# A change to a kernel

A Trainium2 kernel in raw Bass. Each change is traced through the code before it is run; then its result is given, and at the end why.

## The inputs

From the reference program:

~~~python
kernel_name = 'mk_macaron_d2_jaxref_r8_988ce7'
~~~

The reference program's inputs, by name, type and shape:

~~~text
L0_attn_x: float32 [4, 512, 128]
L0_attn_Wq: float32 [128, 128]
L0_attn_bq: float32 [128]
L0_attn_Wk: float32 [128, 128]
L0_attn_bk: float32 [128]
L0_attn_Wv: float32 [128, 128]
L0_attn_bv: float32 [128]
L0_attn_Wo: float32 [128, 128]
L0_attn_bo: float32 [128]
L0_attn_phase: float32 [16, 3]
L0_attn_threshold: float32 []
L0_attn_temperature: float32 []
L0_ffn_wqkv: float32 [2, 128, 1536]
L0_ffn_q_scale: float32 [2, 64]
L0_ffn_k_scale: float32 [2, 64]
L0_ffn_wo: float32 [2, 512, 128]
L0_ffn_ln_g: float32 [2, 128]
L0_ffn_ln_b: float32 [2, 128]
L0_ffn_w1: float32 [2, 128, 682]
L0_ffn_b1: float32 [2, 682]
L0_ffn_w2: float32 [2, 341, 128]
L0_ffn_b2: float32 [2, 128]
L1_attn_qkv_w: float32 [128, 384]
L1_attn_qkv_b: float32 [384]
L1_attn_qn_scale: float32 [8]
L1_attn_qn_bias: float32 [8]
L1_attn_kn_scale: float32 [8]
L1_attn_kn_bias: float32 [8]
L1_attn_ttt_gate: float32 [128, 512]
L1_attn_ttt_val: float32 [128, 512]
L1_attn_ttt_proj: float32 [512, 128]
L1_attn_proj_w: float32 [128, 128]
L1_attn_proj_b: float32 [128]
L1_ffn_ln_gamma: float32 [128]
L1_ffn_ln_beta: float32 [128]
L1_ffn_router_w: float32 [128, 8]
L1_ffn_gate_up_w: float32 [8, 128, 1024]
L1_ffn_down_w: float32 [8, 512, 128]
L1_ffn_shared_gate_up_w: float32 [128, 256]
L1_ffn_shared_down_w: float32 [128, 128]
~~~

## The kernel

This version passes the check below. Parts that the changes do not touch are left out, as marked.

~~~python
import numpy as np
import concourse.bass as bass
from concourse import mybir
from contextlib import ExitStack
F32 = mybir.dt.float32
BF16 = mybir.dt.bfloat16
F32R = mybir.dt.float32r
U32 = mybir.dt.uint32
I32 = mybir.dt.int32
ALU = mybir.AluOpType
ACT = mybir.ActivationFunctionType
AX = mybir.AxisListType
B, L, D = 4, 512, 128
P = 128
TPB = L // P
# ... lines 16 to 27 left out
A_SCALE = float(1.0 / np.sqrt(HD))
MASK_CLAMP = 40.0
MF = 6
E, F, FS = 8, 512, 128
# ... lines 32 to 35 left out
GRAD_SCALE = 2.0 / (B * L * D)
# ... lines 37 to 39 left out
XW = D + 1
# ... lines 41 to 88 left out
START = 1
CARRY = 512
def at(n, per, k=0):
    return n * per + k
def reuse(n, per, k, depth):
    return at(n, per, k - depth + 1 if k >= depth else 0)
def build(nc, I, out, stop=None):
    ctx = ExitStack()
    with ctx:
# ... lines 98 to 105 left out
        def s(name):
            name = carried[name][0] if name in carried else name
            if name not in sems:
                sems[name] = ctx.enter_context(nc.semaphore(name))
            return sems[name]
        def sb(name, shape, dt=F32):
            return ctx.enter_context(nc.sbuf_tensor(name, shape, dt))
        PS = ctx.enter_context(nc.psum_tensor("PS", [P, 8, 512], F32))
# ... lines 114 to 120 left out
        xT = sb("xT", [P, B, L])
# ... lines 122 to 124 left out
        mean_w = sb("mean_w", [P, P])
# ... lines 126 to 130 left out
        c_eps, c_tiny, c_norm, c_1e6, c_one, c_zero, c_neg = (col[:, i:i + 1] for i in range(7))
# ... lines 132 to 138 left out
        mcol = sb("mcol", [P, 2])
# ... lines 140 to 146 left out
        lnc, lnq, lnr, lnt = (sb(n, [P, L]) for n in ("ln_centered", "ln_square", "ln_rstd", "ln_scaled"))
        BIG, ARENA, ARENA_R = 12400, 31300, 22784
        with ExitStack() as plain:
            big = plain.enter_context(nc.sbuf_tensor("big", [P, BIG], F32))
            arena = plain.enter_context(nc.sbuf_tensor("arena", [P, ARENA], F32))
# ... lines 152 to 186 left out
        first_ln = {"ffn0": 0, "attn": 12, "ffn1": 16, "moe0": 28, "ttt": 32, "moe1": 36}
# ... lines 188 to 191 left out
        def ln_mean(src, bank):
            nc.tensor.matmul(PS[:, bank, :], mean_w[:], src, start=True, stop=True).then_inc(s("ln_sums"), 1)
        def ln_variance(e, bank):
            pe = nc.tensor
            pe.wait_ge(s("ln_squared"), START + e + 1)
            pe.matmul(PS[:, bank, :], mean_w[:], lnq[:], start=True, stop=True).then_inc(s("ln_sums"), 1)
# ... lines 198 to 200 left out
        def ln_square(e):
            act = nc.scalar
            act.wait_ge(s("ln_centred"), START + e + 1)
            act.activation(lnq[:], lnc[:], ACT.Square).then_inc(s("ln_squared"), 1)
        def ln_rstd(e, var_bank):
            act = nc.scalar
            act.wait_ge(s("ln_sums"), START + at(e, 2, 2))
            act.activation(lnr[:], PS[:, var_bank, :], ACT.Ln, bias=c_eps).then_inc(s("ln_rstd_step"), 1)
            act.wait_ge(s("ln_rstd_step"), START + at(e, 2, 1))
            act.activation(lnr[:], lnr[:], ACT.Exp, scale=-0.5).then_inc(s("ln_rstd_step"), 1)
# ... lines 211 to 213 left out
        def ln_centre(src, e, mean_bank):
            v = nc.vector
            v.wait_ge(s("ln_sums"), START + at(e, 2, 1))
            v.tensor_tensor(lnc[:], src, PS[:, mean_bank, :], ALU.subtract).then_inc(s("ln_centred"), 1)
        def ln_scale(e, gamma, beta, dst, free=()):
            v = nc.vector
            v.wait_ge(s("ln_rstd_step"), START + at(e, 2, 2))
            v.scalar_tensor_tensor(lnt[:], lnc[:], gamma, lnr[:], ALU.mult, ALU.mult).then_inc(s("ln_scaled_done"), 1)
            v.wait_ge(s("ln_scaled_done"), START + e + 1)
            for name, count in free:
                v.wait_ge(s(name), START + count)
            v.tensor_scalar(dst, lnt[:], beta, None, ALU.add).then_inc(s("ln_done"), 1)
# ... lines 226 to 228 left out
        def product(pe, bank, weights, hi, lo, first=True, last=True):
            w_hi, w_lo = weights
            pe.matmul(bank, w_hi, hi, start=first, stop=False)
            pe.matmul(bank, w_hi, lo, start=False, stop=False)
            return pe.matmul(bank, w_lo, hi, start=False, stop=last)
# ... lines 234 to 242 left out
        end, taken[0] = taken[0], start
# ... lines 244 to 288 left out
        def ffn_pe(pe, f):
# ... lines 290 to 297 left out
            def project(N, layer, j):
# ... lines 299 to 306 left out
                product(pe, PS[:, 5, :], w, *h).then_inc(s("proj"), 1)
                w = tuple(a[:, layer, 2 * c:2 * c + 2, :, :].rearrange("p a b c -> p (a b c)") for a in (wswap_hi, wswap_lo))
                product(pe, PS[:, 6, :], w, *h).then_inc(s("proj"), 1)
# ... lines 310 to 314 left out
            def project_values(N, layer, i):
# ... lines 316 to 320 left out
                product(pe, PS[:, i % 2, :], (h_hi[:, off:off + P], h_lo[:, off:off + P]), wqkv_hi[:, layer, 2 * INNER:],
# ... lines 322 to 376 left out
            def tail(N, layer, b, nx):
# ... lines 378 to 387 left out
                ln_mean(h2[:], 3)
                fill(3, 4)
                ln_variance(e, 4)
                fill(5, 6, 7)
                pe.wait_ge(s("ln_done"), START + e + 1)
# ... lines 393 to 403 left out
        def ffn_act(act, f):
            def enter(N, layer, b, part):
                e = e_input(f, b, part is None)
                if layer == 0 and part in (0, None):
                    ln_square(e)
                if layer == 0 and part in (1, None):
                    ln_rstd(e, 6)
                if part in (0, 1):
                    return
                if layer == 0:
                    act.wait_ge(s("ln_done"), START + e + 1)
# ... lines 415 to 418 left out
                act.activation(h_hi[64:128, WINDOW + 1:WINDOW + L], y[64:128, b, 0:L - 1], ACT.Copy).then_inc(s("h_ready"), 1)
            def project(N, layer, j):
                act.wait_ge(s("rot_cos"), START + at(N, PIECES, j + 1))
                act.wait_ge(s("qk_sums"), START + reuse(N, PIECES, j, 2))
                act.activation(t_sq[:, j % 2, :], PS[:, 5, :], ACT.Square).then_inc(s("qk_squared"), 1)
            def normalise(N, j, fresh):
# ... lines 425 to 428 left out
                act.activation(t_rn[:, j % 2, :], PS[:, 7, :], ACT.Ln, bias=c_tiny, scale=2.0 ** LS).then_inc(s("qk_log"), 1)
                act.wait_ge(s("qk_log"), START + J + 1)
                act.activation(t_rn[:, j % 2, :], t_rn[:, j % 2, :], ACT.Exp, bias=c_norm, scale=-0.5).then_inc(s("qk_rnorm"), 1)
            def project_values(N, layer, i):
                if i % 2 == 0:
# ... lines 434 to 436 left out
                    act.activation(vs[:, i // TPB, i % TPB, :], PS[:, 0, :], ACT.Copy).then_inc(s("v_act"), 1)
            def step(N, u, nx):
                if nx and u == 0:
                    enter(*nx, 0)
                if u < UNITS:
                    act.wait_ge(s("nmax_ready"), START + at(N, UNITS, u + 1))
                    act.wait_ge(s("p_normed"), START + reuse(N, UNITS, u, 2))
                    for t in range(TPB):
                        act.activation(pr[:, u % 2, t, :], PS[:, u % 2, t * P:(t + 1) * P], ACT.Exp,
                                       bias=nmax[:, u % 2, t:t + 1],
# ... lines 447 to 454 left out
                if u >= 3 and u % 2 and u <= UNITS + 1:
# ... lines 456 to 459 left out
                    act.activation(oT[:, c, :], PS[:, 4, :], ACT.Copy).then_inc(s("oT_ready"), 1)
            def tail(N, layer, b, nx):
# ... lines 462 to 468 left out
                act.activation(h2[64:128, 1:L], y[64:128, b, 0:L - 1], ACT.Copy).then_inc(s("h2_ready"), 1)
                fill(2)
                ln_square(e)
                fill(4)
                ln_rstd(e, 4)
                fill(6)
                for c, (o, n) in enumerate(HCH):
                    act.wait_ge(s("ffn_proj"), START + at(N, 6, 2 * c + 2))
                    act.wait_ge(s("hid_ready"), START + reuse(N, 3, c, 2))
                    act.activation(gl[0:n, c % 2, :], PS[0:n, 5 + c % 2, :], ACT.Gelu,
                                   bias=fcol[0:n, layer, 10 + c:11 + c]).then_inc(s("gelu_ready"), 1)
# ... lines 480 to 483 left out
            for w, hi, _ in ffn_weights():
                act.activation(hi, w, ACT.Copy).then_inc(s("weights_high"), 1)
            ffn_walk(act, f, enter, project, normalise, project_values, step, tail)
        def ffn_dve(v, f):
            def enter(N, layer, b, part):
                e = e_input(f, b, part is None)
                if layer == 0 and part in (0, None):
                    ln_centre(xT[:, b, :], e, 5)
                if part in (0, 1):
                    return
                if layer == 0:
                    ln_scale(e, c_one, c_zero, y[:, b, :])
                    v.wait_ge(s("ln_done"), START + e + 1)
# ... lines 497 to 502 left out
                v.tensor_tensor(h_lo[0:64, WINDOW:], y[0:64, b, :], h_hi[0:64, WINDOW:].bitcast(F32),
                                ALU.subtract).then_inc(s("h_ready"), 1)
                v.tensor_tensor(h_lo[64:128, WINDOW + 1:WINDOW + L], y[64:128, b, 0:L - 1],
                                h_hi[64:128, WINDOW + 1:WINDOW + L].bitcast(F32), ALU.subtract).then_inc(s("h_ready"), 1)
# ... lines 507 to 553 left out
            def tail(N, layer, b, nx):
# ... lines 555 to 559 left out
                v.tensor_tensor(y[:, b, :], y[:, b, :], PS[:, 2, :], ALU.add).then_inc(s("wo_added"), 1)
# ... lines 561 to 565 left out
                ln_centre(h2[:], e, 3)
                fill(3)
                fill(5)
                ln_scale(e, fcol[:, layer, 4:5], fcol[:, layer, 5:6], ln2)
                fill(7)
                for c, (o, n) in enumerate(HCH):
                    v.wait_ge(s("gelu_ready"), START + at(N, 3, c + 1))
                    v.scalar_tensor_tensor(hid[0:n, c, :], PS[0:n, 2 + c % 2, :], fcol[0:n, layer, 7 + c:8 + c],
                                           gl[0:n, c % 2, :], ALU.add, ALU.mult).then_inc(s("hid_ready"), 1)
                v.wait_ge(s("ffn_out"), START + at(N, 1, 1))
                v.scalar_tensor_tensor(y[:, b, :], PS[:, 4, :], fcol[:, layer, 6:7], y[:, b, :], ALU.add,
                                       ALU.add).then_inc(s("y_added"), 1)
                if layer == DEPTH - 1:
                    v.wait_ge(s("y_added"), START + at(N, 1, 1))
                    v.scalar_tensor_tensor(xT[:, b, :], y[:, b, :], 0.5, xT[:, b, :], ALU.mult, ALU.add).then_inc(s("x_ready"), 1)
            if f:
                v.wait_ge(s("ffn_loaded"), START + 80)
            for k, (w, hi, lo) in enumerate(ffn_weights()):
                v.wait_ge(s("weights_high"), START + FFN_SPLITS * f + k + 1)
                v.tensor_tensor(lo, w, hi.bitcast(F32), ALU.subtract).then_inc(s("low_by_dve"), 1)
            ffn_walk(v, f, enter, project, normalise, project_values, step, tail)
        def ffn_pool(g, f):
            def project(N, layer, j):
# ... lines 589 to 591 left out
                g.tensor_tensor(t_rot[:, j % 2, :], t_cos[:, j % 2, :], t_sin[:, j % 2, :], ALU.add).then_inc(s("qk_rotated"), 1)
# ... lines 593 to 622 left out
        def load_sync(sp):
# ... lines 624 to 627 left out
            for name, dst in (("xT", xT[:]), ("con", con[:]), ("fcol", fcol[:]), ("wqkv", wqkv), ("wswap", wswap)):
# ... lines 629 to 637 left out
            for name, dst in (("sgu", sgu), ("sdn", sdn), ("rw", rw), ("mcol", mcol)):
# ... lines 639 to 647 left out
        def load_dve(v):
# ... lines 649 to 653 left out
            v.tensor_scalar(mean_w[:], ones, 1.0 / D, None, ALU.mult).then_inc(s("consts"), 1)
# ... lines 655 to 664 left out
        def mask_factors(v):
# ... lines 666 to 676 left out
            then(v.tensor_scalar(ang[h, 3:6], phase[h, 0:3], pi / 2, None, ALU.add))
# ... lines 678 to 680 left out
            for part in (two_pi_hi, two_pi_lo):
                then(v.scalar_tensor_tensor(ang[h, 0:6], ang_f[h, 0:6], -part, ang[h, 0:6], ALU.mult, ALU.add))
            for op, bound, turn in ((ALU.is_gt, pi, -two_pi_hi), (ALU.is_lt, -pi, two_pi_hi)):
                then(v.tensor_scalar(ang_f[h, 0:6], ang[h, 0:6], bound, turn, op, ALU.mult))
                then(v.tensor_tensor(ang[h, 0:6], ang[h, 0:6], ang_f[h, 0:6], ALU.add))
# ... lines 686 to 695 left out
            angle_sum(sin_q, t, ca, s0, sa, c0, ALU.add)
            angle_sum(cos_q, t, sa, s0, ca, c0, ALU.subtract)
            angle_sum(cos_z, t, sh, s2, ch, c2, ALU.subtract)
            angle_sum(sin_z, t, ch, s2, sh, c2, ALU.add)
            angle_sum(m_k[h, 0, :], t, sa, s1, ca, c1, ALU.subtract)
            angle_sum(sin_k, t, ca, s1, sa, c1, ALU.add)
# ... lines 702 to 704 left out
            then(v.tensor_scalar(m_q[h, 5, :], sa, 0.0, phase[h, 3:4], ALU.mult, ALU.subtract))
# ... lines 706 to 711 left out
            then(v.tensor_scalar(acol[:, 4:5], acol[:, 3:4], 1e-6, -1.0, ALU.add, ALU.mult))
# ... lines 713 to 738 left out
        def attn_proj_pe(pe):
            pe.wait_ge(s("x_ready"), START + x_of("attn"))
            pe.wait_ge(s("attn_loaded"), START + 48)
            with pe.Fori(0, B) as b:
                e = b + first_ln["attn"]
                ln_pe(xT[:, b, :], e, 4, 5)
                pe.wait_ge(s("ln_done"), START + e + 1)
# ... lines 746 to 752 left out
        def attn_proj_act(act):
            act.wait_ge(s("x_ready"), START + x_of("attn"))
            with act.Fori(0, B) as b:
                e = b + first_ln["attn"]
                ln_act(e, 5)
                for i in range(2):
                    act.wait_ge(s("a_proj"), START + at(b, 3, i + 1))
                    act.wait_ge(s("a_split"), START + at(b, 10))
                    act.activation(f_qk[:, i, :], PS[:, i, :], ACT.Identity, bias=acol[:, 6:7] if i == 0 else acol[:, 1:2],
                                   scale=A_SCALE if i == 0 else 1.0).then_inc(s("a_biased"), 1)
        def attn_proj_dve(v):
            v.wait_ge(s("x_ready"), START + x_of("attn"))
            with v.Fori(0, B) as b:
                e = b + first_ln["attn"]
                ln_dve(xT[:, b, :], e, 4, c_one, c_zero, xn, free=[("a_proj", at(b, 3))])
                v.wait_ge(s("a_proj"), START + at(b, 3, 3))
                v.tensor_tensor(v_all[:, bass.ds(b * TPB, TPB), :], PS[:, 2, :].rearrange("p (a b) -> p a b", a=TPB),
                                bv_row[:].unsqueeze(1).broadcast_to([P, TPB, P]), ALU.add).then_inc(s("a_values"), 1)
                v.wait_ge(s("parts_stored"), START + at(b, 96))
                for st in range(5):
                    for i in range(2):
# ... lines 774 to 780 left out
                        else:
                            ins = v.tensor_tensor(rest[:, i, st // 2, :], src, parts[:, i, st // 2, :], ALU.subtract)
# ... lines 783 to 896 left out
        def attn_act(act):
            act.wait_ge(s("mask_rows"), START + 2)
            def scored(i, st):
                for t in range(TPB):
# ... lines 901 to 904 left out
                    act.activation(pp[:, st % 2, t, :], PS[:, t, :], ACT.Exp, bias=a_nmax[:, st % 2, t:t + 1]).then_inc(s("a_exp"), 1)
            def quarter(i, q):
# ... lines 907 to 909 left out
                for k, (func, bias, scale) in enumerate(((ACT.Exp, 0.0, 1.0), (ACT.Ln, 1.0, 1.0), (ACT.Exp, 0.0, -1.0),
                                                         (ACT.Ln, c_1e6, 1.0), (ACT.Exp, 0.0, 0.3))):
                    if k:
                        act.wait_ge(s("mask_stage"), START + at(i, MASK_OPS * STEPS, MASK_OPS * q + k))
                    act.activation(z, z, func, bias=bias, scale=scale).then_inc(s("mask_stage"), 1)
            def values(i, st):
# ... lines 916 to 919 left out
                act.activation(o_sb[:, hp, b, :], PS[:, 6, 0:P], ACT.Copy).then_inc(s("o_copied"), 1)
# ... lines 921 to 962 left out
        def attn_out_dve(v):
            v.wait_ge(s("o_loaded"), START + 32)
            def added(b):
                v.wait_ge(s("a_out"), START + b + 1)
                v.scalar_tensor_tensor(xT[:, b, :], PS[:, b, :], acol[:, 2:3], xT[:, b, :], ALU.add, ALU.add).then_inc(s("x_ready"), 1)
# ... lines 968 to 976 left out
        NT = B * TPB
# ... lines 978 to 982 left out
        sgu_hi, sgu_lo = carve([2 * FS], F32R), carve([2 * FS], F32R)
        sdn_hi, sdn_lo = carve([D], F32R), carve([D], F32R)
        xh, xl = carve([4, P], F32R), carve([4, P], F32R)
        start = taken[0]
        hT_hi, hT_lo = carve([2, FCH, P], F32R), carve([2, FCH, P], F32R)
        end, taken[0] = taken[0], start
# ... lines 989 to 994 stand in the diff
        yl = carve([2, 2, TPB, D])
        assert taken[0] == end
        oh = carve([2, NT, E])
        best = carve([8, NT])
        w12 = carve([2, NT])
        picks = carve([NT, E], BF16)
# ... lines 1001 to 1009 left out
        xt = carve([NT, 2, XW])
        end, taken[0] = taken[0], start
        xg = carve([NBLK, XW])
        assert taken[0] >= end
        lg = lnq[:, 0:3 * NT * E].rearrange("p (a b c) -> p a b c", a=3, b=NT)
        cand, rest2, slot = (lnc[:, i * NT * E:(i + 1) * NT * E].rearrange("p (a b) -> p a b", a=NT) for i in range(3))
        eb_c = lnr[:, 0:NBLK * E].rearrange("p (a b) -> p a b", a=NBLK)
        stage_memory(big)
        carve([E, 2 * F])
# ... lines 1019 to 1024 stand in the diff
            return at(m, NUNIT, B + j)
        def upto_reuse(m, j, depth):
            return upto(m, max(j - depth + 1, 0))
        def split_weights(e):
            if e == E:
                return (sgu[:], sgu_hi, sgu_lo), (sdn[:], sdn_hi, sdn_lo)
            return ((gu[:, e, :], gu_hi[:, e, :], gu_lo[:, e, :]),
                    (dn[:, e, :, :], dn2[:, e, :, 0, :], dn2[:, e, :, 1, :]))
        def split_high(act, m):
            for e in range(E + 1):
                if e < E and e % 4 == 0:
                    act.wait_ge(s(f"experts{e // 4}_loaded"), START + 128 * (m + 1))
                for w, hi, _ in split_weights(e):
                    act.activation(hi, w, ACT.Copy).then_inc(s("weights_high"), 1)
        def split_low(v, m):
            for e in range(E + 1):
                for i, (w, hi, lo) in enumerate(split_weights(e)):
                    v.wait_ge(s("weights_high"), START + 2 * FFN_SPLITS + SPLITS * m + 2 * e + i + 1)
                    v.tensor_tensor(lo, w, hi.bitcast(F32), ALU.subtract).then_inc(s("low_by_dve"), 1)
        def moe_pe(pe, m):
            pe.wait_ge(s("x_ready"), START + x_of(f"moe{m}"))
            pe.wait_ge(s("late_loads"), START + 208)
            def route_input(b):
                e = b + first_ln[f"moe{m}"]
                pe.wait_ge(s("ln_done"), START + e + 1)
                for t in range(TPB):
                    i = b * TPB + t
                    mm = pe.matmul(PS[:, 5, i * E:(i + 1) * E], m_next[:, b, t * P:(t + 1) * P], rw[:], start=True, stop=True)
                mm.then_inc(s("logits"), 1)
# ... lines 1054 to 1068 stand in the diff
            pe.matmul(PS[:, 0, 0:NT * E], before_b, flat, start=True, stop=False, skip_group_check=True)
            for i in range(NT - 1):
                dst = PS[:, 0, (i + 1) * E:NT * E].rearrange("p (a b) -> p a b", b=E)
                mm = pe.matmul(dst, ones_b, picks[:, i, :].unsqueeze(1).broadcast_to([P, NT - 1 - i, E]), start=False,
                               stop=i == NT - 2, skip_group_check=True)
# ... lines 1074 to 1089 stand in the diff
                    if j == a:
                        pe.wait_ge(s(f"xg{g}_loaded"), START + 16 * (m + 1))
                pe.wait_ge(s("unit_in_low"), CARRY + upto(m, j))
                k = j % 4
                pe.transpose(PS[:, 7, k * P:(k + 1) * P], xg[:, j, 0:D], ident).then_inc(s("xin_turned"), 1)
            def expert_of(j):
                return pe.value_load(eb[0:1, j:j + 1], min_val=0, max_val=E - 1)
            def proj(j, e):
                hi, lo = xh[:, j % 4, :], xl[:, j % 4, :]
                pe.wait_ge(s("unit_in_low"), CARRY + upto(m, j + 1))
                for half, (name, old) in enumerate((("unit_clipped", 2), ("unit_hidden", 2))):
# ... lines 1101 to 1104 left out
                    pe.matmul(bank, hi, w_hi, start=True, stop=False)
                    pe.matmul(bank, lo, w_hi, start=False, stop=False)
                    pe.matmul(bank, hi, w_lo, start=False, stop=True).then_inc(s("unit_proj"), 1)
            def turn(j):
                pe.wait_ge(s("unit_hidden"), CARRY + upto(m, j + 1))
                pe.wait_ge(s("unit_low"), CARRY + upto_reuse(m, j, 2))
                for c in range(FCH):
                    tr = pe.transpose(PS[:, 4 + j % 2, c * P:(c + 1) * P], hh[:, j % 2, c * P:(c + 1) * P], ident)
                tr.then_inc(s("hidden_turned"), 1)
            def down(j, e):
                pe.wait_ge(s("unit_low"), CARRY + upto(m, j + 1))
                pe.wait_ge(s("unit_out"), CARRY + upto(m, j))
# ... lines 1117 to 1122 left out
                mm.then_inc(s("unit_down"), 1)
# ... lines 1124 to 1140 left out
                for t in range(TPB):
                    tr = pe.transpose(PS[:, b, t * P:(t + 1) * P], yl[:, b % 2, 0, t, :], ident)
                tr.then_inc(s("y_turned"), 1)
        def moe_act(act, m):
            act.wait_ge(s("x_ready"), START + x_of(f"moe{m}"))
            def tokens(b):
                act.wait_ge(s("tokens_turned"), START + b + B * m + 1)
# ... lines 1148 to 1176 stand in the diff
                act.activation(xh[:, j % 4, :], PS[:, 7, (j % 4) * P:(j % 4 + 1) * P], ACT.Copy).then_inc(s("unit_in_high"), 1)
            turned_in(0)
            turned_in(1)
            for u in range(NBLK + 2):
                if u < NBLK:
                    act.wait_ge(s("unit_clipped"), CARRY + upto(m, u + 1))
                    act.wait_ge(s("unit_hidden"), CARRY + upto_reuse(m, u, 2))
                    act.activation(sl[:, u % 2, :], gc[:, u % 2, :], ACT.Silu).then_inc(s("unit_silu"), 1)
                if u + 2 < NBLK:
                    turned_in(u + 2)
                if u >= 2:
                    j = u - 2
                    act.wait_ge(s("hidden_turned"), CARRY + at(m, NBLK, j + 1))
                    act.wait_ge(s("unit_down"), CARRY + upto_reuse(m, j, 2))
                    act.activation(hT_hi[:, j % 2, :, :].rearrange("p a b -> p (a b)"), PS[:, 4 + j % 2, :],
                                   ACT.Copy).then_inc(s("unit_high"), 1)
        def moe_dve(v, m):
            v.wait_ge(s("x_ready"), START + x_of(f"moe{m}"))
            chain = [0]
            def then(ins):
                chain[0] += 1
                ins.then_inc(s("route_step"), 1)
                v.wait_ge(s("route_step"), START + at(m, ROUTE_STEPS, chain[0]))
            def per_token(a):
# ... lines 1201 to 1223 stand in the diff
            then(v.tensor_tensor(lg[:, 2, :, :], lg[:, 1, :, :], per_token(best[:, 2, :]), ALU.mult))
            ramp = con[:, C_RAMP:C_RAMP + E]
            for i, p in enumerate((lg[:, 2, :, :], rest2)):
                if i:
                    then(v.scalar_tensor_tensor(rest2, oh[:, 0, :, :], -2.0, lg[:, 2, :, :], ALU.mult, ALU.add))
                then(v.tensor_reduce(best[:, 3 + i, :], p, AX.X, ALU.max))
                then(v.tensor_tensor(cand, p, per_token(best[:, 3 + i, :]), ALU.is_equal))
# ... lines 1231 to 1233 left out
            v.tensor_tensor(picks, oh[:, 0, :, :], oh[:, 1, :, :], ALU.add).then_inc(s("picked"), 1)
            then(v.tensor_tensor(best[:, 6, :], best[:, 3, :], best[:, 4, :], ALU.add))
# ... lines 1236 to 1239 left out
            then(v.tensor_reduce(count, PS[:, 6, 0:NT * E].rearrange("p (a b) -> p b a", b=E), AX.X, ALU.add))
            full = con[:, C_FULL:C_FULL + 16].unsqueeze(1).broadcast_to([P, E, 16])
            then(v.tensor_tensor(blk_c, count.unsqueeze(2).broadcast_to([P, E, 16]), full, ALU.is_gt))
            then(v.tensor_reduce(blk_n, blk_c, AX.X, ALU.add))
            tri = con[:, C_TRI:C_TRI + E * E].rearrange("p (a b) -> p a b", a=E)
            then(v.tensor_tensor(blk_t, tri, blk_n.unsqueeze(1).broadcast_to([P, E, E]), ALU.mult))
            then(v.tensor_reduce(blk_x, blk_t, AX.X, ALU.add))
            v.wait_ge(s("ranks"), START + 2 * m + 2)
            then(v.scalar_tensor_tensor(slot, per_expert(blk_x), float(P), PS[:, 0, 0:NT * E].rearrange("p (a b) -> p a b", b=E),
                                        ALU.mult, ALU.add))
            for i in range(2):
                then(v.tensor_tensor(cand, oh[:, i, :, :], slot, ALU.mult))
                then(v.tensor_reduce(pos_f[:, i, :], cand, AX.X, ALU.add))
            v.tensor_copy(pos_u, pos_f).then_inc(s("placed"), 1)
            then(v.tensor_tensor(blk_i, blk_x, blk_n, ALU.add))
            number = con[:, C_BLK:C_BLK + NBLK].unsqueeze(2).broadcast_to([P, NBLK, E])
            then(v.tensor_tensor(eb_c, number, blk_i.unsqueeze(1).broadcast_to([P, NBLK, E]), ALU.is_ge))
            then(v.tensor_reduce(eb_f, eb_c, AX.X, ALU.add))
            then(v.tensor_scalar(eb, eb_f, float(E - 1), None, ALU.min))
            assert chain[0] == ROUTE_STEPS, chain
            split_low(v, m)
            def sh_input(b):
# ... lines 1262 to 1284 stand in the diff
                                ALU.subtract).then_inc(s("unit_in_low"), 1)
            for g, (a, z) in enumerate(XGROUPS):
                v.wait_ge(s(f"xg{g}_loaded"), START + 16 * (m + 1))
                v.tensor_copy(ids_u[:, a:z], xg[:, a:z, D]).then_inc(s("ids_ready"), 1)
                if g == 0:
                    turned_in(0)
                    turned_in(1)
            for u in range(NBLK + 3):
                if u < NBLK:
                    v.wait_ge(s("unit_proj"), CARRY + 2 * upto(m, u) + 1)
                    v.wait_ge(s("unit_silu"), CARRY + upto_reuse(m, u, 2))
                    v.tensor_scalar(gc[:, u % 2, :], PS[:, u % 2, :], 10.0, -10.0, ALU.min, ALU.max).then_inc(s("unit_clipped"), 1)
                if 0 <= u - 1 < NBLK:
                    j = u - 1
                    v.wait_ge(s("unit_silu"), CARRY + upto(m, j + 1))
                    v.wait_ge(s("unit_proj"), CARRY + 2 * upto(m, j) + 2)
                    v.wait_ge(s("hidden_turned"), CARRY + reuse(m, NBLK, j, 2))
                    v.tensor_tensor(hh[:, j % 2, :], sl[:, j % 2, :], PS[:, 2 + j % 2, :], ALU.mult).then_inc(s("unit_hidden"), 1)
                if u + 2 < NBLK:
                    turned_in(u + 2)
                if 0 <= u - 2 < NBLK:
                    j = u - 2
                    v.wait_ge(s("unit_high"), CARRY + upto(m, j + 1))
                    v.tensor_tensor(hT_lo[:, j % 2, :, :].rearrange("p a b -> p (a b)"), PS[:, 4 + j % 2, :],
                                    hT_hi[:, j % 2, :, :].rearrange("p a b -> p (a b)").bitcast(F32),
                                    ALU.subtract).then_inc(s("unit_low"), 1)
                if 0 <= u - 3 < NBLK:
                    j = u - 3
                    v.wait_ge(s("unit_down"), CARRY + upto(m, j + 1))
                    o = (j % 2) * 2 * D
                    v.tensor_reduce(xg[:, j, 0:D], PS[:, 6, o:o + 2 * D].rearrange("p (a b) -> p b a", a=2), AX.X,
                                    ALU.add).then_inc(s("unit_out"), 1)
            def added(b):
                v.wait_ge(s("y_turned"), START + b + B * m + 1)
                v.scalar_tensor_tensor(xT[:, b, :], PS[:, b, :], 0.5, xT[:, b, :], ALU.mult, ALU.add).then_inc(s("x_ready"), 1)
            for b in range(B):
# ... lines 1321 to 1323 left out
                w = [w12[:, i, b * TPB:(b + 1) * TPB].unsqueeze(2).broadcast_to([P, TPB, D]) for i in range(2)]
                v.tensor_tensor(y1, y1, w[0], ALU.mult).then_inc(s("y_combined"), 1)
                v.wait_ge(s("y_combined"), START + 2 * n + 1)
                v.wait_ge(s("y2_weighed"), START + n + 1)
                v.tensor_tensor(y1, y1, y2, ALU.add).then_inc(s("y_combined"), 1)
                if b:
                    added(b - 1)
# ... lines 1331 to 1341 stand in the diff
                        g.indirect_dma_start(out=xs_dram[m], out_offset=bass.IndirectOffsetOnAxis(ap=pos_u[:, i, n:n + 1], axis=0),
                                             in_=xt[:, n, i, :], in_offset=None).then_inc(s("x_scattered"), 16)
            for j in range(NBLK):
                g.wait_ge(s("unit_out"), CARRY + upto(m, j + 1))
                for k, (a, z) in enumerate(XGROUPS):
                    if j == a:
# ... lines 1348 to 1381 left out
        end, taken[0] = taken[0], start
# ... lines 1383 to 1386 left out
        assert taken[0] <= end
        taken[0] = end
# ... lines 1389 to 1400 left out
        def ttt_proj_pe(pe):
            pe.wait_ge(s("x_ready"), START + x_of("ttt"))
            pe.wait_ge(s("late_loads"), START + 208)
            ln_pe(xT[:, 0, :], first_ln["ttt"], 6, 7)
            def one(b, last):
                e = b + first_ln["ttt"]
                pe.wait_ge(s("ln_done"), START + e + 1)
# ... lines 1408 to 1414 left out
                if not last:
                    ln_pe(xT[:, b + 1, :], e + 1, 6, 7)
# ... lines 1417 to 1422 left out
        def ttt_proj_act(act):
# ... lines 1424 to 1426 left out
            ln_act(first_ln["ttt"], 7)
            def one(b, last):
                e = b + first_ln["ttt"]
                for i in range(3):
# ... lines 1431 to 1434 left out
                    act.activation(dst, PS[:, i, :], ACT.Identity, bias=tcol[:, 4 + i:5 + i] if i < 2 else v_bias,
                                   scale=1.0 if i < 2 else GRAD_SCALE).then_inc(s("t_biased"), 1)
                    if i == 1:
                        act.wait_ge(s("t_biased"), START + at(b, 3, 2))
                        act.activation(rsq, raw, ACT.Square).then_inc(s("t_squared"), 1)
                act.wait_ge(s("t_proj"), START + at(b, 4, 4))
                c = at(b, 4)
                act.activation(rlog, PS[:, 3:5, :], ACT.Ln, bias=c_tiny, scale=2.0 ** LS).then_inc(s("t_norm_step"), 1)
                act.wait_ge(s("t_norm_step"), START + c + 1)
                act.activation(rlog, rlog, ACT.Exp, bias=c_neg, scale=0.5).then_inc(s("t_norm_step"), 1)
                if not last:
                    ln_square(e + 1)
                act.wait_ge(s("t_norm_step"), START + c + 2)
                act.activation(rlog, rlog, ACT.Ln, bias=c_1e6).then_inc(s("t_norm_step"), 1)
                act.wait_ge(s("t_norm_step"), START + c + 3)
                act.activation(rlog, rlog, ACT.Exp, scale=-1.0).then_inc(s("t_norm_step"), 1)
                if not last:
                    ln_rstd(e + 1, 7)
            over_batches(act, one)
        def ttt_proj_dve(v):
# ... lines 1455 to 1458 left out
            ln_dve(xT[:, 0, :], first_ln["ttt"], 6, c_one, c_zero, t_xn)
            def one(b, last):
                e = b + first_ln["ttt"]
                if not last:
                    ln_centre(xT[:, b + 1, :], e + 1, 6)
# ... lines 1464 to 1469 left out
                v.tensor_scalar(k_s, raw[:, 1, :], tcol[:, 3:4], None, ALU.add).then_inc(s("k_staged"), 1)
                for i, dst in enumerate((qT, kT)):
                    v.tensor_scalar(dst[:, b, :], raw[:, i, :], tcol[:, 2 * i + 1:2 * i + 2], None, ALU.add)
                if not last:
                    ln_scale(e + 1, c_one, c_zero, t_xn, free=[("t_proj", at(b, 4, 3))])
# ... lines 1475 to 1536 left out
        def grad_act(act, step):
            with act.Fori(0, B) as b:
                n = b + B * step
                for t in range(TPB + 1):
                    if t < TPB:
# ... lines 1542 to 1544 left out
                        act.activation(g_m[:, t % 2, :], PS[:, t % 2, :], ACT.Sigmoid, scale=-1.0).then_inc(s("g_sig"), 1)
                    if t >= 1:
# ... lines 1547 to 1549 left out
                        act.activation(hT[:, :, (t - 1) * P:t * P], PS[:, 4, :].rearrange("p (a b) -> p a b", a=4),
                                       ACT.Copy).then_inc(s("hT_ready"), 1)
                act.wait_ge(s("dp_turned"), START + n + 1)
                act.wait_ge(s("grads"), START + at(n, 2))
                act.activation(dp_tok.rearrange("p a b -> p (a b)"), PS[:, 4, :], ACT.Copy).then_inc(s("dp_tok_ready"), 1)
        def grad_dve(v, step):
# ... lines 1556 to 1561 left out
            with v.Fori(0, B) as b:
# ... lines 1563 to 1577 left out
                v.scalar_tensor_tensor(dp, PS[:, 5, :], GRAD_SCALE, vT[:, b, :], ALU.mult, ALU.subtract).then_inc(s("dp_ready"), 1)
# ... lines 1579 to 1586 left out
                for i, bank in enumerate((7, 6, 5)):
                    v.tensor_tensor(grad[:, i, :], grad[:, i, :], PS[:, bank, :], ALU.add).then_inc(s("grad_added"), 1)
        def grad_pool(g, step):
            with g.Fori(0, B) as b:
# ... lines 1591 to 1595 left out
                for t in range(TPB):
# ... lines 1597 to 1601 left out
                    g.tensor_tensor(g_d[:, j, :], g_d[:, j, :], sg[:, j, :], ALU.add).then_inc(s("g_slope"), 1)
# ... lines 1603 to 1635 left out
        def ns_act(act, step):
# ... lines 1637 to 1639 left out
            for j in range(3):
                if j:
                    act.wait_ge(s("ns_sumsq"), START + v3 + j)
                act.activation(gsq, grad[:, j, :], ACT.Square, accum_out=nrm[:, 0, j:j + 1]).then_inc(s("ns_sumsq"), 1)
            act.wait_ge(s("ns_norm"), START + step + 1)
            act.activation(nrm[:, 1, 0:3], PS[:, 0, 0:3], ACT.Ln, bias=c_tiny, scale=2.0 ** LS).then_inc(s("ns_scale_step"), 1)
            act.wait_ge(s("ns_scale_step"), START + 4 * step + 1)
            act.activation(nrm[:, 2, 0:3], nrm[:, 1, 0:3], ACT.Exp, bias=c_neg, scale=0.5).then_inc(s("ns_scale_step"), 1)
            for j in range(3):
                act.wait_ge(s("ns_T0"), START + v3 + j + 1)
                act.activation(XT[j].rearrange("p a b -> p (a b)"), PS[:, 3 + j, :], ACT.Copy).then_inc(s("ns_T0_copied"), 1)
            with act.Fori(0, NS_ITERS) as it:
                n = it + NS_ITERS * step
                for j in range(3):
                    act.wait_ge(s("ns_A"), START + at(n, 3, j + 1))
                    act.activation(A_s[j], PS[:, j, 0:P], ACT.Copy).then_inc(s("ns_A_copied"), 1)
                for j in range(3):
                    act.wait_ge(s("ns_XTB"), START + at(n, 3, j + 1))
                    act.activation(XT[j].rearrange("p a b -> p (a b)"), PS[:, 6 + j % 2, :], ACT.Copy).then_inc(s("ns_XT"), 1)
        def ns_dve(v, step):
            v3 = 3 * step
            v.wait_ge(s("ns_scale_step"), START + 4 * step + 2)
            v.tensor_scalar(nrm[:, 3, 0:3], nrm[:, 2, 0:3], 1e-7, None, ALU.add).then_inc(s("ns_scale_step"), 1)
# ... lines 1663 to 1667 left out
            with v.Fori(0, NS_ITERS) as it:
                n = it + NS_ITERS * step
                for j in range(3):
                    v.wait_ge(s("ns_A_copied"), START + at(n, 3, j + 1))
                    v.scalar_tensor_tensor(A_b[j], A_s[j], NS_B, a_ident, ALU.mult, ALU.add).then_inc(s("ns_A_poly"), 1)
                for j in range(3):
                    v.wait_ge(s("ns_A2"), START + at(n, 3, j + 1))
                    v.wait_ge(s("ns_A_poly"), START + at(n, 3, j + 1))
                    v.scalar_tensor_tensor(B_s[j], PS[:, j, P:2 * P], NS_C, A_b[j], ALU.mult, ALU.add).then_inc(s("ns_B"), 1)
# ... lines 1677 to 1683 left out
            for dst, src in ((th_g[:], X[0]), (th_v[:], X[1]), (th_pT[:], X[2]), (flat(th_p[:]), flat(XT[2]))):
                v.scalar_tensor_tensor(dst, src, -LR, dst, ALU.mult, ALU.add).then_inc(s("theta_ready"), 1)
# ... lines 1686 to 1705 left out
        def apply_act(act):
            with act.Fori(0, B) as b:
                for c in range(4):
                    act.wait_ge(s("q_proj"), START + at(b, 8, 2 * c + 1))
                    act.wait_ge(s("q_hidden"), START + reuse(b, 4, c, 2))
                    act.activation(sg[:, c % 2, :], PS[:, c % 2, :], ACT.Silu).then_inc(s("q_silu"), 1)
                act.wait_ge(s("q_down"), START + b + 1)
                act.wait_ge(s("q_out"), START + b)
                act.activation(dp, PS[:, 4, :], ACT.Copy).then_inc(s("q_down_copied"), 1)
        def apply_dve(v):
            with v.Fori(0, B) as b:
# ... lines 1717 to 1723 left out
                v.scalar_tensor_tensor(xT[:, b, :], PS[:, 5, :], tcol[:, 7:8], xT[:, b, :], ALU.add, ALU.add).then_inc(s("x_ready"), 1)
# ... lines 1725 to 1727 left out
        def _(sp):
# ... lines 1729 to 1737 left out
            for m in range(2):
                if f"moe{m}" in run:
# ... lines 1740 to 1742 left out
            sp.dma_start(out, xT[:]).then_inc(s("out_stored"), 16)
# ... lines 1744 to 1746 left out
        def _(pe):
            pe.wait_ge(s("consts"), START + 7)
            for st in run:
# ... lines 1750 to 1759 left out
                elif st[:3] == "moe":
# ... lines 1761 to 1768 left out
        def _(act):
            load_act(act)
            for st in run:
# ... lines 1772 to 1779 left out
                elif st[:3] == "moe":
# ... lines 1781 to 1788 left out
        def _(v):
            load_dve(v)
            v.wait_ge(s("rot_scaled"), START + 8)
            for st in run:
# ... lines 1793 to 1802 left out
                elif st[:3] == "moe":
# ... lines 1804 to 1812 left out
        def _(g):
            for name in sorted(set(sems) - {"x_scattered", "y_scattered"}):
                g.sem_inc(sems[name], START)
            for st in run:
# ... lines 1817 to 1823 left out
                elif st[:3] == "moe":
# ... lines 1825 to 1831 left out
def _layouts(i):
# ... lines 1833 to 1861 left out
    return {
        "xT": f(g["L0_attn_x"].transpose(2, 0, 1)),
# ... lines 1864 to 1874 left out
        "mcol": cols(g["L1_ffn_ln_gamma"], g["L1_ffn_ln_beta"]),
# ... lines 1876 to 1890 left out
~~~

## The check

Each version is built for the chip and then run in the instruction-level simulator with its race detector on. The run must end, and the outputs must be finite and agree with the reference within bounds. A version can fail by a data race, a semaphore race, a deadlock, NaN or inf, wrong values, a read of memory that it has not written, or a refusal by the build. The simulator fills memory that was never written with NaN and refuses most reads of bytes that still belong to an earlier tile. The race detector takes semaphore waits and drains, with what follows from them, as order. Queue order serves between TensorE's matmuls and transposes, except in the row-tile case below; on another engine it does not order a compute instruction's write after an earlier compute instruction's read, whatever the distance. It also counts as data races, when nothing orders them, two engines on one PSUM bank and 32-partition quadrant, reads included; two matmuls from different row tiles of one tiling mode into one bank and quadrant; and two Pool instructions in which different Q7 cores both read or both write the same 16 partitions, the cores being counted from each operand's start partition. A wait on an engine's compute instruction covers its earlier compute instructions. Most reads of SBUF or PSUM bytes last written under another tensor's name are refused, padding included.

## Change 1, to the kernel above

~~~diff
--- before.py
+++ after.py
@@ -989,6 +989,9 @@
         m_hi, m_lo, mh_hi, mh_lo = (carve([L], F32R) for _ in range(4))
         assert taken[0] == end
         memory[0] = arena
+        LN_SETS = ((lnc, lnq, lnr, lnt), tuple(arena[:, end - i * L:end - (i - 1) * L] for i in (1, 2, 3, 4)))
+        LN_BANK = (6, 7, 0, 6)
+        MEAN_AT, VAR_AT = (1, 2, 3, 6), (4, 5, 7, 8)
         start = taken[0]
         m_next = carve([B, L])
         end, taken[0] = taken[0], start
@@ -1019,6 +1022,7 @@
         gc, sl, hh = (carve([2, F]) for _ in range(3))
         SPLITS = 2 * (E + 1)
         NUNIT = B + NBLK
+        SH_HIDDEN = ((mh_hi, mh_lo), tuple(a.rearrange("p a b -> p (a b)") for a in (xh, xl)))
         def shared(m, b):
             return at(m, NUNIT, b)
         def upto(m, j):
@@ -1054,15 +1058,25 @@
                 for t in range(TPB):
                     tr = pe.transpose(PS[:, 1 + b, t * P:(t + 1) * P], m_next[:, b, t * P:(t + 1) * P], ident)
                 tr.then_inc(s("tokens_turned"), 1)
-            for b in range(B):
-                e = b + first_ln[f"moe{m}"]
-                if b >= 2:
-                    pe.wait_ge(s("ln_rstd_step"), START + at(e - 2, 2, 1))
-                ln_mean(xT[:, b, :], 6 + b % 2)
-                if b:
-                    route_input(b - 1)
-                ln_variance(e, 6 + b % 2)
-            route_input(B - 1)
+            def mean(b):
+                if b == 3:
+                    pe.wait_ge(s("ln_rstd_step"), START + at(first_ln[f"moe{m}"], 2, 1))
+                ln_mean(xT[:, b, :], LN_BANK[b])
+            def variance(b):
+                pe.wait_ge(s("ln_squared"), START + b + first_ln[f"moe{m}"] + 1)
+                pe.matmul(PS[:, LN_BANK[b], :], mean_w[:], LN_SETS[b % 2][1][:], start=True, stop=True).then_inc(s("ln_sums"), 1)
+            mean(0)
+            mean(1)
+            mean(2)
+            variance(0)
+            variance(1)
+            mean(3)
+            variance(2)
+            route_input(0)
+            variance(3)
+            route_input(1)
+            route_input(2)
+            route_input(3)
             pe.wait_ge(s("picked"), START + m + 1)
             flat = picks.rearrange("p a b -> p (a b)")
             pe.matmul(PS[:, 6, 0:NT * E], ones_b, flat, start=True, stop=True).then_inc(s("ranks"), 1)
@@ -1074,16 +1088,23 @@
             mm.then_inc(s("ranks"), 1)
             pe.wait_ge(s("low_by_dve"), START + 2 * FFN_SPLITS + SPLITS * (m + 1))
             pe.wait_ge(s("tokens_act"), START + B * (m + 1))
-            pe.wait_ge(s("tokens_dve"), START + B * (m + 1))
             pe.wait_ge(s("route_step"), START + at(m, ROUTE_STEPS, ROUTE_STEPS))
-            for b in range(B):
-                n = shared(m, b)
-                pe.wait_ge(s("unit_in_low"), CARRY + n + 1)
-                product(pe, PS[:, 0, :], (sgu_hi[:, 0:FS], sgu_lo[:, 0:FS]), m_hi, m_lo).then_inc(s("unit_proj"), 1)
-                product(pe, PS[:, 1, :], (sgu_hi[:, FS:2 * FS], sgu_lo[:, FS:2 * FS]), m_hi, m_lo).then_inc(s("unit_proj"), 1)
-                pe.wait_ge(s("unit_low"), CARRY + n + 1)
-                pe.wait_ge(s("unit_out"), CARRY + n)
-                product(pe, PS[:, 2, :], (sdn_hi, sdn_lo), mh_hi, mh_lo).then_inc(s("unit_down"), 1)
+            def sh_proj(b):
+                pe.wait_ge(s("unit_in_low"), CARRY + shared(m, b) + 1)
+                o = 2 * (b % 2)
+                pe.wait_ge(s("unit_clipped"), CARRY + shared(m, max(b - 1, 0)))
+                product(pe, PS[:, o, :], (sgu_hi[:, 0:FS], sgu_lo[:, 0:FS]), m_hi, m_lo).then_inc(s("unit_proj"), 1)
+                pe.wait_ge(s("unit_hidden"), CARRY + shared(m, max(b - 1, 0)))
+                product(pe, PS[:, o + 1, :], (sgu_hi[:, FS:2 * FS], sgu_lo[:, FS:2 * FS]), m_hi, m_lo).then_inc(s("unit_proj"), 1)
+            def sh_down(b):
+                pe.wait_ge(s("unit_low"), CARRY + shared(m, b) + 1)
+                pe.wait_ge(s("unit_out"), CARRY + shared(m, max(b - 1, 0)))
+                product(pe, PS[:, 4 + b % 2, :], (sdn_hi, sdn_lo), *SH_HIDDEN[b % 2]).then_inc(s("unit_down"), 1)
+            for b in range(B + 1):
+                if b < B:
+                    sh_proj(b)
+                if b:
+                    sh_down(b - 1)
             pe.wait_ge(s("unit_out"), CARRY + upto(m, 0))
             def turn_in(j):
                 for g, (a, z) in enumerate(XGROUPS):
@@ -1148,29 +1169,49 @@
                 act.activation(xt[:, b * TPB:(b + 1) * TPB, 0, 0:D], PS[:, 1 + b, :].rearrange("p (a b) -> p a b", a=TPB),
                                ACT.Copy).then_inc(s("tokens_act"), 1)
             act.preload_act_table_set("natural_log_exp_and_others")
-            for b in range(B):
+            def square(b):
+                c, q, r, t = LN_SETS[b % 2]
+                act.wait_ge(s("ln_centred"), START + b + first_ln[f"moe{m}"] + 1)
+                act.activation(q[:], c[:], ACT.Square).then_inc(s("ln_squared"), 1)
+            def rstd(b):
+                c, q, r, t = LN_SETS[b % 2]
                 e = b + first_ln[f"moe{m}"]
-                ln_square(e)
-                if b:
-                    tokens(b - 1)
-                ln_rstd(e, 6 + b % 2)
-            tokens(B - 1)
+                act.wait_ge(s("ln_sums"), START + 2 * first_ln[f"moe{m}"] + VAR_AT[b])
+                act.activation(r[:], PS[:, LN_BANK[b], :], ACT.Ln, bias=c_eps).then_inc(s("ln_rstd_step"), 1)
+                act.wait_ge(s("ln_rstd_step"), START + at(e, 2, 1))
+                act.activation(r[:], r[:], ACT.Exp, scale=-0.5).then_inc(s("ln_rstd_step"), 1)
+            square(0)
+            square(1)
+            rstd(0)
+            square(2)
+            rstd(1)
+            tokens(0)
+            square(3)
+            rstd(2)
+            tokens(1)
+            rstd(3)
+            tokens(2)
+            tokens(3)
             act.wait_ge(s("logits_shifted"), START + m + 1)
             act.activation(lg[:, 1, :, :], lg[:, 0, :, :], ACT.Exp).then_inc(s("logits_exp"), 1)
             split_high(act, m)
             def sh_input(b):
                 act.wait_ge(s("unit_proj"), CARRY + 2 * shared(m, b))
                 act.activation(m_hi, m_next[:, b, :], ACT.Copy).then_inc(s("unit_in_high"), 1)
+            def sh_high(b):
+                act.wait_ge(s("unit_hidden"), CARRY + shared(m, b) + 1)
+                act.wait_ge(s("unit_down"), CARRY + shared(m, max(b - 1, 0)))
+                act.activation(SH_HIDDEN[b % 2][0], hh[:, b % 2, :], ACT.Copy).then_inc(s("unit_high"), 1)
             sh_input(0)
             for b in range(B):
-                n = shared(m, b)
-                act.wait_ge(s("unit_clipped"), CARRY + n + 1)
-                act.activation(sl[:, 0, :], gc[:, 0, :], ACT.Silu).then_inc(s("unit_silu"), 1)
+                if b:
+                    sh_high(b - 1)
+                act.wait_ge(s("unit_clipped"), CARRY + shared(m, b) + 1)
+                act.wait_ge(s("unit_hidden"), CARRY + shared(m, max(b - 1, 0)))
+                act.activation(sl[:, b % 2, :], gc[:, b % 2, :], ACT.Silu).then_inc(s("unit_silu"), 1)
                 if b + 1 < B:
                     sh_input(b + 1)
-                act.wait_ge(s("unit_hidden"), CARRY + n + 1)
-                act.wait_ge(s("unit_down"), CARRY + n)
-                act.activation(mh_hi, hh[:, 0, :], ACT.Copy).then_inc(s("unit_high"), 1)
+            sh_high(B - 1)
             def turned_in(j):
                 act.wait_ge(s("xin_turned"), CARRY + at(m, NBLK, j + 1))
                 act.wait_ge(s("unit_proj"), CARRY + 2 * upto_reuse(m, j, 4))
@@ -1201,23 +1242,30 @@
                 return a.unsqueeze(2).broadcast_to([P, NT, E])
             def per_expert(a):
                 return a.unsqueeze(1).broadcast_to([P, NT, E])
-            def tokens(b):
-                v.wait_ge(s("tokens_act"), START + b + B * m + 1)
-                v.tensor_copy(xt[:, b * TPB:(b + 1) * TPB, 1, 0:D], xt[:, b * TPB:(b + 1) * TPB, 0, 0:D]).then_inc(
-                    s("tokens_dve"), 1)
             for i in range(2):
                 then(v.tensor_copy(xt[:, :, i, D:D + 1], con[:, C_TOK + i * NT:C_TOK + (i + 1) * NT].unsqueeze(2)))
-            for b in range(B):
+            def centre(b):
+                v.wait_ge(s("ln_sums"), START + 2 * first_ln[f"moe{m}"] + MEAN_AT[b])
+                v.tensor_tensor(LN_SETS[b % 2][0][:], xT[:, b, :], PS[:, LN_BANK[b], :], ALU.subtract).then_inc(s("ln_centred"), 1)
+            def scale(b):
+                c, q, r, t = LN_SETS[b % 2]
                 e = b + first_ln[f"moe{m}"]
-                ln_centre(xT[:, b, :], e, 6 + b % 2)
-                if b:
-                    tokens(b - 1)
-                ln_scale(e, mcol[:, 0:1], mcol[:, 1:2], m_next[:, b, :])
+                v.wait_ge(s("ln_rstd_step"), START + at(e, 2, 2))
+                v.scalar_tensor_tensor(t[:], c[:], mcol[:, 0:1], r[:], ALU.mult, ALU.mult).then_inc(s("ln_scaled_done"), 1)
+                v.wait_ge(s("ln_scaled_done"), START + e + 1)
+                v.tensor_scalar(m_next[:, b, :], t[:], mcol[:, 1:2], None, ALU.add).then_inc(s("ln_done"), 1)
+            centre(0)
+            centre(1)
+            scale(0)
+            centre(2)
+            scale(1)
+            centre(3)
+            scale(2)
+            scale(3)
             v.wait_ge(s("logits"), START + B * (m + 1))
             logits = PS[:, 5, 0:NT * E].rearrange("p (a b) -> p a b", a=NT)
             then(v.tensor_reduce(best[:, 0, :], logits, AX.X, ALU.max))
             v.tensor_tensor(lg[:, 0, :, :], logits, per_token(best[:, 0, :]), ALU.subtract).then_inc(s("logits_shifted"), 1)
-            tokens(B - 1)
             v.wait_ge(s("logits_exp"), START + m + 1)
             then(v.tensor_reduce(best[:, 1, :], lg[:, 1, :, :], AX.X, ALU.add))
             then(v.reciprocal(best[:, 2, :], best[:, 1, :]))
@@ -1262,23 +1310,33 @@
                 v.wait_ge(s("unit_in_high"), CARRY + shared(m, b + 1))
                 v.wait_ge(s("unit_proj"), CARRY + 2 * shared(m, b))
                 v.tensor_tensor(m_lo, m_next[:, b, :], m_hi.bitcast(F32), ALU.subtract).then_inc(s("unit_in_low"), 1)
+            def sh_low(b):
+                hi, lo = SH_HIDDEN[b % 2]
+                v.wait_ge(s("unit_high"), CARRY + shared(m, b) + 1)
+                v.wait_ge(s("unit_down"), CARRY + shared(m, max(b - 1, 0)))
+                v.tensor_tensor(lo, hh[:, b % 2, :], hi.bitcast(F32), ALU.subtract).then_inc(s("unit_low"), 1)
+            def sh_added(b):
+                v.wait_ge(s("unit_down"), CARRY + shared(m, b) + 1)
+                v.scalar_tensor_tensor(xT[:, b, :], PS[:, 4 + b % 2, :], 0.5, xT[:, b, :], ALU.mult, ALU.add).then_inc(s("unit_out"), 1)
             sh_input(0)
             for b in range(B):
                 n = shared(m, b)
+                o = 2 * (b % 2)
                 v.wait_ge(s("unit_proj"), CARRY + 2 * n + 1)
-                v.wait_ge(s("unit_silu"), CARRY + n)
-                v.tensor_scalar(gc[:, 0, :], PS[:, 0, :], 10.0, -10.0, ALU.min, ALU.max).then_inc(s("unit_clipped"), 1)
+                v.wait_ge(s("unit_silu"), CARRY + shared(m, max(b - 1, 0)))
+                v.tensor_scalar(gc[:, b % 2, :], PS[:, o, :], 10.0, -10.0, ALU.min, ALU.max).then_inc(s("unit_clipped"), 1)
+                if b:
+                    sh_low(b - 1)
                 if b + 1 < B:
                     sh_input(b + 1)
                 v.wait_ge(s("unit_silu"), CARRY + n + 1)
                 v.wait_ge(s("unit_proj"), CARRY + 2 * n + 2)
-                v.wait_ge(s("unit_high"), CARRY + n)
-                v.tensor_tensor(hh[:, 0, :], sl[:, 0, :], PS[:, 1, :], ALU.mult).then_inc(s("unit_hidden"), 1)
-                v.wait_ge(s("unit_high"), CARRY + n + 1)
-                v.wait_ge(s("unit_down"), CARRY + n)
-                v.tensor_tensor(mh_lo, hh[:, 0, :], mh_hi.bitcast(F32), ALU.subtract).then_inc(s("unit_low"), 1)
-                v.wait_ge(s("unit_down"), CARRY + n + 1)
-                v.scalar_tensor_tensor(xT[:, b, :], PS[:, 2, :], 0.5, xT[:, b, :], ALU.mult, ALU.add).then_inc(s("unit_out"), 1)
+                v.wait_ge(s("unit_high"), CARRY + shared(m, max(b - 1, 0)))
+                v.tensor_tensor(hh[:, b % 2, :], sl[:, b % 2, :], PS[:, o + 1, :], ALU.mult).then_inc(s("unit_hidden"), 1)
+                if b:
+                    sh_added(b - 1)
+            sh_low(B - 1)
+            sh_added(B - 1)
             def turned_in(j):
                 v.wait_ge(s("unit_in_high"), CARRY + upto(m, j + 1))
                 v.tensor_tensor(xl[:, j % 4, :], PS[:, 7, (j % 4) * P:(j % 4 + 1) * P], xh[:, j % 4, :].bitcast(F32),
@@ -1331,11 +1389,14 @@
             added(B - 1)
         ROUTE_STEPS = 2 + 1 + 3 + 11 + 4 + 5 + 1 + 4 + 4
         def moe_pool(g, m):
+            for b in range(B):
+                g.wait_ge(s("tokens_act"), START + b + B * m + 1)
+                g.tensor_copy(xt[:, b * TPB:(b + 1) * TPB, 1, 0:D], xt[:, b * TPB:(b + 1) * TPB, 0, 0:D]).then_inc(
+                    s("tokens_pool"), 1)
             g.wait_ge(s("placed"), START + m + 1)
+            g.wait_ge(s("tokens_pool"), START + B * (m + 1))
             g.wait_ge(s("late_loads"), START + 208)
             for b in range(B):
-                g.wait_ge(s("tokens_act"), START + b + B * m + 1)
-                g.wait_ge(s("tokens_dve"), START + b + B * m + 1)
                 for t in range(TPB):
                     n = b * TPB + t
                     for i in range(2):
~~~

### Trace

1. The hunks, in order.
 - Memory: `LN_SETS` adds a second four-buffer layer-norm set in the last 4·L = 2048 words before `end`; `LN_BANK`, `MEAN_AT` and `VAR_AT` are tables.
 - `SH_HIDDEN` adds xh/xl as the second hidden pair.
 - PE: layer-norm order on banks 6, 7, 0, 6; the `tokens_dve` wait goes; the shared expert is pipelined on banks 0-3 and 4/5.
 - ACT: `square`, `rstd` and `sh_high` follow that order.
 - DVE: `centre`, `scale`, `sh_low` and `sh_added`; the copy of xt slot 0 to slot 1 leaves.
 - Pool: it takes that copy, with a new semaphore `tokens_pool`.

2. Do the `ln_sums` tables match PE's issue order? mean0=1, mean1=2, mean2=3, variance0=4, variance1=5, mean3=6, variance2=7, variance3=8. `MEAN_AT = (1, 2, 3, 6)` and `VAR_AT = (4, 5, 7, 8)` agree, and the stage total of 8 keeps the next stage's base.

3. Is a bank overwritten early?
 - Variance(b) waits for `ln_squared`, which follows `ln_centred`, so the mean has been read.
 - mean(3) reuses bank 6 and waits `ln_rstd_step` >= START + 2·first + 1, which is the Ln read of variance(0).
 - Bank 0 for b=2 is written next by the ranks matmuls after `picked`, which follows all of the layer norms.

4. Is a layer-norm buffer overwritten early?
 - centre(2) writes set 0's c after scale(0). That scale waited for Exp0 (which follows square(0)) and for `ln_scaled_done`.
 - square(2) writes q after rstd(0) waited for sum 4, so variance(0) has read it.
 - rstd(2) writes r after square(3) waited for centre(3), which is behind scale(1) and so behind scale(0)'s read.
 - scale(2) writes t, which scale(0)'s final `tensor_scalar` read. scale(1) waited on its own `ln_scaled_done`, a later DVE instruction, and that covers the read.
 - scale(3) against scale(1) is covered by scale(2)'s wait in the same way.

5. Where does set 1 lie? hT_hi and hT_lo take 2·(2·FCH·P) = 2048 words, and m_hi to mh_lo take 4·512 = 2048, asserted to the same `end`. The new slices cover exactly that range. m_next starts at `end`. m_hi is first written by ACT after `logits_shifted`, behind `logits` and so behind scale(3). Those bytes are rewritten under the carved F32R views before they are read as such. The helper behind `carve` is left out. Before the first centre, `x_ready` orders the previous stage.

6. Can the layer-norm order block? PE reaches variance(0) after centre(0) and square(0). ACT then does rstd(0), which lets mean(3) run, and DVE does scale(0) then centre(2). square(2) and rstd(1) follow, then scale(1) and centre(3). tokens(0) needs `tokens_turned` from route_input(0), and route_input(0) stands behind variance(2). Variance(2) needs only square(2), which is ahead of tokens(0) on ACT. square(3) follows tokens(0), and variance(3) follows route_input(0). The order drains.

7. Shared expert, with N the base.
 - sh_proj(2) overwrites bank 0 after `unit_clipped` N+1 and bank 1 of its pair after `unit_hidden` N+1. Both are unit 0's reads.
 - sh_down(2) overwrites bank 4 after `unit_out` N+1.
 - For b=0, bank 0's slot read is covered by the `route_step` wait and banks 1-4 by `tokens_act`.
 - sh_high(2) waits `unit_down` N+1, which follows down(0) and, through `unit_low`, DVE's read of the hi half.
 - hh slot 0 at b=2 was read by sh_low(0). DVE's sh_added(0) waited `unit_down` N+1, behind `unit_low` N+1, so that same-engine overwrite is ordered.
 - xh/xl return to routed units only after PE's `unit_out` wait at `upto(m, 0)`, which gates the input transposes.

8. Does the shared pipeline block? DVE b=0: clip0, sh_input(1) after proj count 2, hidden0. ACT b=1 starts with sh_high(0), which needs hidden0. PE runs sh_proj(1), then sh_down(0) after sh_low(0), and DVE calls sh_low(0) before hidden1. sh_added(0) follows hidden1 and needs down(0). The last trip ends with sh_low(3), sh_down(3), sh_added(3). No cycle appears.

9. The Pool copy: legal operands? Both are SBUF fp32 on the same partitions, with no PSUM. xt slot 0 is ready after `tokens_act`. The scatter reads slot 1 only after the `tokens_pool` wait, if that wait can be met.

10. Can it be met? Every count here is offset by START = 1. That offset comes from the Pool body:
 `for name in sorted(set(sems) - {"x_scattered", "y_scattered"}): g.sem_inc(sems[name], START)`.
 The loop covers only names present in `sems` when it is traced. `s(name)` adds a name at its first use: `if name not in sems: sems[name] = ...`. The bodies stand in the order sp, pe, act, v, g. The removed `tokens_dve` was named by PE and DVE, so it was in the dictionary. `tokens_pool` appears only in `moe_pool`, in the copy's `then_inc` and in `g.wait_ge(s("tokens_pool"), START + B * (m + 1))`. `moe_pool` is traced in `for st in run:`, after the loop.

11. Run the numbers. The semaphore starts at 0 and gets no START. In moe0 four copies raise it to 4, and the wait asks for 1 + 4·1 = 5. The only later increments are in moe1 on the same Pool queue, behind this wait. Pool stops before the x scatters, so the xg loads that PE and DVE wait for in `xg{g}_loaded` never have their data, and `x_ready` never reaches moe1's value.

12. Does something else name `tokens_pool` first? Lines 98 to 105 set up `sems` and `carried` and are left out, but nothing printed lists this name. Other printed self-waits, such as `route_step`, `ln_scaled_done` and `y_combined`, are named in bodies that stand before Pool's. The exclusion of `x_scattered` fits a semaphore named by an earlier body and says nothing of `tokens_pool`.

13. Weighing: the layer-norm and shared-expert rewrites close on their waits. The Pool wait is one short on every schedule, in the first MoE stage. The forecast is a hang at `tokens_pool`. The remaining doubt is an unseen pre-registration of names.

Verdict before the run: it deadlocks (chance of passing: 14 in 100).

### Result

The version deadlocked.

~~~text
DeadlockException: Deadlock detected!
simulate(): machine quiescent with 11 timeline(s) still parked — deadlock:
  Core 0: PL waits for an instruction of its own.
  The program has branches, so an instruction said to be still to come may never run.
  Core 0: PL is stuck at I-20588 (EventSemaphore, just before kernel.py:1403): tokens_pool (Sem255) is 4 and must be >= 5. PL I-21004 (TensorCopy, kernel.py:1394) would add 1, but comes 216 instructions after this wait, on the same engine; 3 more instructions would add to it.
  Core 0: ACT is stuck at I-13772 (EventSemaphore, just before kernel.py:1218): a_split (Sem108) is 512 and must be >= 513. PE I-4825 (Matmult, kernel.py:1115) would add 1, but comes 1 instruction after I-4824, where PE is stuck; 77 more instructions would add to it.
  Core 0: SP is stuck at I-371 (DMACopy, kernel.py:1420): x_scattered (Sem120) is 0 and must be >= 512. PL I-20591 (DMACopy, kernel.py:1403) would add 16, but comes 2 instructions after I-20588, where PL is stuck; 63 more instructions would
~~~

## Trying a fix

Steps 10 and 11 found this: PL holds `tokens_pool` (Sem255) at 4 and asks for 5, I-21004 being moe1's copy, behind the wait. The repair must match the base: waiting for `B * (m + 1)` changes one line and still counts every copy.

~~~diff
--- before.py
+++ after.py
@@ -1395,5 +1395,5 @@
                     s("tokens_pool"), 1)
             g.wait_ge(s("placed"), START + m + 1)
-            g.wait_ge(s("tokens_pool"), START + B * (m + 1))
+            g.wait_ge(s("tokens_pool"), B * (m + 1))
             g.wait_ge(s("late_loads"), START + 208)
             for b in range(B):
~~~

The semaphore starts at 0, so the waits ask for 4 in moe0 and 8 in moe1, exactly the copies made by then. moe1's copies stand behind moe0's wait, so no count can be met early. No other printed line names the semaphore. The remaining risk is a fault hidden behind the hang, in the pipelined shared expert or in the reuse of its buffers by routed units; their waits close on the printed lines. Chance of passing: 86 in 100.

The patched version passed the check.

The run confirms that the wait is now met and that no second fault hid behind the hang in the simulator; the patched version was not run on a chip. It cures the fault: the wait still covers all four copies of its stage, with no added order and no part of the change given up. Another repair, not run here, would match them from the other side: naming `tokens_pool` before Pool's loop would supply START and keep the old wait.

## Why change 1 failed

The rule comes from the code: Pool's loop gives START only to names already in `sems`, and `s(name)` registers a name at first use. A semaphore first named in a Pool body traced after that loop therefore counts from 0.

The replaced `tokens_dve` was named in `moe_pe` and `moe_dve`, whose bodies stand before Pool's, so it did receive START.

A chip would hang too: the count cannot be met there either, and the Trainium skill's page on debugging hangs lists unsatisfiable semaphore waits as a cause.

The trace in hindsight. The cause was reached before the run, and steps 10 and 11 decided it. One sentence of step 10 is too wide: "Every count here is offset by START = 1" does not hold for the `unit_*` waits, which use `CARRY`, nor for `x_scattered`, which the loop excludes. The argument about `tokens_pool` does not rest on it.

Step 12 left a doubt over lines 98 to 105; the semaphore's value at the hang settles that nothing gave the name its START. Step 5 left the helper behind `carve` open. The patched version passes with the other hunks of the change intact, which supports the conclusions of steps 2 to 9 in the simulator, though it tests none of those hunks alone.

To carry over. When a change adds a semaphore to a kernel that gives semaphores a starting count in a loop over registered names, check whether the new name is first used before that loop is traced. If it is, and the loop does not exclude it, its waits must add the offset; otherwise they must leave the offset out, as the patch does. Then compare the increments that can come before each wait with the count that it asks for.
